# A change to a kernel

A Trainium2 kernel in Tile for eight cores. Each change is traced through the code before it is run; then its result is given, and at the end why.

## The inputs

From the reference program:

~~~python
kernel_name = 'mk_prb_d1_jaxref_r8_ec6bf3'
_drawn_inputs = setup_float32
def setup_float32(seed: int=0):
    np.random.seed(seed)
    _w = jnp.asarray
    def _L0_attn_setup():
        import jax, jax.numpy as jnp
        import numpy as np
        import math
        EMB = 128
        HEADS = 16
        B, S = (2, 256)
        key = jax.random.key(0)
        k_x, k_wq, k_bq, k_wu, k_bu = jax.random.split(key, 5)
        lim = 1.0 / math.sqrt(EMB)
        x = jax.random.normal(k_x, (B, S, EMB), dtype=jnp.float32)
        wq = jax.random.uniform(k_wq, (EMB, EMB), jnp.float32, -lim, lim)
        bq = jax.random.uniform(k_bq, (EMB,), jnp.float32, -lim, lim)
        wu = jax.random.uniform(k_wu, (EMB, EMB), jnp.float32, -lim, lim)
        bu = jax.random.uniform(k_bu, (EMB,), jnp.float32, -lim, lim)
        return {'x': x, 'wq': wq, 'bq': bq, 'wu': wu, 'bu': bu}
    _L0_attn_in = _L0_attn_setup()
    def _L0_ffn_setup():
        import jax, jax.numpy as jnp
        import numpy as np
        D_IN, D_HID = (128, 512)
        def _ternary(key, shape):
            return jax.random.randint(key, shape, -1, 2).astype(jnp.float32)
        def _tlin(x, w, s):
            return jnp.einsum('bsi,oi->bso', x, w) * s
        key = jax.random.key(0)
        ks = jax.random.split(key, 12)
        inv = lambda fan: 1.0 / np.sqrt(fan).astype(np.float32)
        return {'x': jax.random.normal(ks[0], (4, 256, D_IN), dtype=jnp.float32), 'w1_w': _ternary(ks[1], (D_HID, D_IN)), 'w1_s': jax.random.uniform(ks[2], (D_HID,), dtype=jnp.float32) * inv(D_IN), 'w2_w': _ternary(ks[3], (D_HID, D_IN)), 'w2_s': jax.random.uniform(ks[4], (D_HID,), dtype=jnp.float32) * inv(D_IN), 'h1_w': _ternary(ks[5], (D_HID, D_HID)), 'h1_s': jax.random.uniform(ks[6], (D_HID,), dtype=jnp.float32) * inv(D_HID), 'h2_w': _ternary(ks[7], (D_HID, D_HID)), 'h2_s': jax.random.uniform(ks[8], (D_HID,), dtype=jnp.float32) * inv(D_HID), 'w3_w': _ternary(ks[9], (D_IN, D_HID)), 'w3_s': jax.random.uniform(ks[10], (D_IN,), dtype=jnp.float32) * inv(D_HID)}
    _L0_ffn_in = _L0_ffn_setup()
    _d = {'L0_attn_x': _L0_attn_in['x'], 'L0_attn_wq': _L0_attn_in['wq'], 'L0_attn_bq': _L0_attn_in['bq'], 'L0_attn_wu': _L0_attn_in['wu'], 'L0_attn_bu': _L0_attn_in['bu'], 'L0_ffn_w1_w': _L0_ffn_in['w1_w'], 'L0_ffn_w1_s': _L0_ffn_in['w1_s'], 'L0_ffn_w2_w': _L0_ffn_in['w2_w'], 'L0_ffn_w2_s': _L0_ffn_in['w2_s'], 'L0_ffn_h1_w': _L0_ffn_in['h1_w'], 'L0_ffn_h1_s': _L0_ffn_in['h1_s'], 'L0_ffn_h2_w': _L0_ffn_in['h2_w'], 'L0_ffn_h2_s': _L0_ffn_in['h2_s'], 'L0_ffn_w3_w': _L0_ffn_in['w3_w'], 'L0_ffn_w3_s': _L0_ffn_in['w3_s']}
    _x0 = _d['L0_attn_x']
    _d['L0_attn_x'] = jax.random.normal(jax.random.fold_in(jax.random.key(0), 1), (32, 256, 128), dtype=_x0.dtype)
    del _x0
    return _d
def setup_float32(seed=0):
    import zlib
    import numpy as np
    out = dict(_drawn_inputs(seed))
    spreads = {}
    factors = {}
    for name, (base, spread) in spreads.items():
        noise = np.random.default_rng([zlib.crc32(name.encode()), seed]).standard_normal(out[name].shape)
        drawn = base * np.exp(spread * noise) if base else spread * noise
        out[name] = jnp.asarray(drawn.astype(out[name].dtype))
    for name, factor in factors.items():
        out[name] = (out[name] * factor).astype(out[name].dtype)
    return out
def setup_inputs():
    return {k: jnp.asarray(v).astype(jnp.bfloat16) for k, v in setup_float32(0).items()}
~~~

## The kernel

This version passes the check below.

~~~python
from contextlib import ExitStack
from concourse import mybir
from concourse.masks import make_identity
from concourse.replica_groups import get_cc_xor_peer_info
F32 = mybir.dt.float32
BF = mybir.dt.bfloat16
AF = mybir.ActivationFunctionType
OP = mybir.AluOpType
AX = mybir.AxisListType
ET = mybir.EngineType
def input_shard_spec():
    return {"L0_attn_x": (("core_a", "core_b", "hbm"), None, None)}
def kernel(tc, ins, outs):
    with ExitStack() as st:
        _body(tc, ins, outs, st)
def _body(tc, ins, outs, st):
    nc = tc.nc
    out = outs[0]
    x_d = ins["L0_attn_x"]
    sb = st.enter_context(tc.sbuf_pool(name="sb", bufs=1))
    pp = st.enter_context(tc.sbuf_pool(name="pp", bufs=3))
    early = st.enter_context(ExitStack())
    psS = early.enter_context(tc.psum_pool(name="psS", bufs=3))
    psM = early.enter_context(tc.psum_pool(name="psM", bufs=2))
    st.enter_context(tc.manual_schedule(engines={ET.PE, ET.Activation, ET.DVE, ET.SP, ET.Pool}))
    def sbt(name, shape, dt=BF):
        return sb.tile(shape, dt, name=name)
    def big():
        return psS.tile([128, 2, 512], F32, name="S")
    def bank():
        return psM.tile([128, 512], F32, name="M")
    cur = [None]
    evac = []
    def flush():
        for f in evac:
            f()
        evac.clear()
    def slot(first=False):
        if first or cur[0] is None:
            flush()
            cur[0] = bank()
            return cur[0][:, 0:256]
        return cur[0][:, 256:512]
    xs = sbt("xs", [128, 4, 2, 128])
    xv = x_d.rearrange("b (p a) e -> p b a e", a=2)
    nc.sync.dma_start(out=xs[:, 0:2], in_=xv[:, 0:2])
    nc.scalar.dma_start(out=xs[:, 2:4], in_=xv[:, 2:4])
    zz = sbt("zz", [128, 512])
    nc.vector.memset(zz[:], 0.0)
    bq4 = sbt("bq4", [128, 16])
    nc.vector.memset(bq4[:], 0.0)
    eps = sbt("eps", [128, 1], F32)
    nc.vector.memset(eps[:], 1e-5)
    scr = sbt("scr", [128, 2], F32)
    nc.scalar.activation(out=scr[:, 0:1], in_=eps[:], func=AF.Sqrt)
    wqz = sbt("wqz", [128, 16, 32])
    nc.vector.memset(wqz[:], 0.0)
    w1n = sbt("w1n", [128, 4, 128])
    nc.sync.dma_start(out=w1n[:], in_=ins["L0_ffn_w1_w"].rearrange("(p c) i -> p c i", c=4))
    wqn = sbt("wqn", [128, 128])
    nc.sync.dma_start(out=wqn[:], in_=ins["L0_attn_wq"][:, :])
    w2n = sbt("w2n", [128, 4, 128])
    nc.sync.dma_start(out=w2n[:], in_=ins["L0_ffn_w2_w"].rearrange("(p c) i -> p c i", c=4))
    sv2 = sbt("sv2", [128, 4])
    nc.sync.dma_start(out=sv2[:], in_=ins["L0_ffn_w2_s"].rearrange("(p c) -> p c", c=4))
    h1n = sbt("h1n", [128, 4, 512])
    nc.sync.dma_start(out=h1n[:], in_=ins["L0_ffn_h1_w"].rearrange("(c p) i -> p c i", c=4))
    def bload(name, n):
        t = sbt(name + "_b", [128, n])
        nc.sync.dma_start(out=t[:], in_=ins[name].rearrange("(o e) -> o e", o=1).to_broadcast([128, n]))
        return t
    h1b = bload("L0_ffn_h1_s", 512)
    wun = sbt("wun", [128, 128])
    nc.sync.dma_start(out=wun[:], in_=ins["L0_attn_wu"][:, :])
    h2n = sbt("h2n", [128, 4, 512])
    nc.sync.dma_start(out=h2n[:], in_=ins["L0_ffn_h2_w"].rearrange("(c p) i -> p c i", c=4))
    h2b = bload("L0_ffn_h2_s", 512)
    w3n = sbt("w3n", [128, 512])
    nc.sync.dma_start(out=w3n[:], in_=ins["L0_ffn_w3_w"][:, :])
    s3b = bload("L0_ffn_w3_s", 128)
    bub = bload("L0_attn_bu", 128)
    ident = sbt("ident", [128, 128])
    make_identity(nc, ident[:])
    I32 = sbt("I32", [128, 4, 8])
    nc.gpsimd.tensor_copy(I32[:], ident[:].rearrange("p (x q) -> p x q", x=4)[:, :, 0:8])
    sv1 = sbt("sv1", [128, 4])
    nc.gpsimd.dma_start(out=sv1[:], in_=ins["L0_ffn_w1_s"].rearrange("(p c) -> p c", c=4))
    bqT = ins["L0_attn_bq"].rearrange("(j d) -> d j", d=8)
    for r in range(4):
        nc.gpsimd.dma_start(out=bq4[32 * r:32 * r + 8, :], in_=bqT)
    w1s = sbt("w1s", [128, 4, 128])
    w2s = sbt("w2s", [128, 4, 128])
    for ws, wn, sv in ((w1s, w1n, sv1), (w2s, w2n, sv2)):
        nc.gpsimd.tensor_tensor(out=ws[:], in0=wn[:], in1=sv[:].rearrange("p (c o) -> p c o", o=1).to_broadcast([128, 4, 128]), op=OP.mult)
    Vsb = sbt("Vsb", [128, 16, 2, 4, 9])
    nc.gpsimd.memset(Vsb[:, :, :, :, 8:9], 1.0)
    wur = sbt("wur", [128, 2, 4, 2, 2, 8])
    wv = wun[:].rearrange("e (h b j d) -> e h j b d", h=2, b=4, j=2)
    for h in range(2):
        for jj in range(2):
            nc.gpsimd.tensor_copy(wur[:, jj, :, h], wv[:, h, jj].rearrange("e b (o d) -> e b o d", o=1).to_broadcast([128, 4, 2, 8]))
    resid = sbt("resid", [128, 8, 128], F32)
    res2 = sbt("res2", [128, 8, 128], F32)
    ones = sbt("ones", [128, 1])
    nc.gpsimd.memset(ones[:], 1.0)
    nc.gpsimd.tensor_tensor(out=resid[:], in0=xs[:].rearrange("p b a e -> p (b a) e"),
                            in1=bub[:].rearrange("p (o e) -> p o e", o=1).to_broadcast([128, 8, 128]), op=OP.add)
    wt = big()
    def warm(n):
        for _ in range(n):
            nc.tensor.matmul(wt[:, 0, :], lhsT=zz[:, 0:128], rhs=zz[:], start=True, stop=True, skip_group_check=True)
    st6 = sbt("st6", [128, 8, 6], F32)
    mv = sbt("mv", [128, 8, 2], F32)
    sd = sbt("sd", [128, 8], F32)
    rstd = sbt("rstd", [128, 8], F32)
    nb = sbt("nb", [128, 8], F32)
    xn = sbt("xn", [128, 8, 128])
    xT = sbt("xT", [128, 1024])
    w12T = sbt("w12T", [128, 8, 128])
    def stats(i):
        nc.vector.bn_stats(out=st6[:, i, :], in_=xs[:, i // 2, i % 2, :])
    def aggr(hf):
        for i in range(4 * hf, 4 * hf + 4):
            nc.vector.bn_aggr(out=mv[:, i, :], in_=st6[:, i, :])
    def rs(hf):
        s4 = slice(4 * hf, 4 * hf + 4)
        nc.vector.reciprocal(out=rstd[:, s4], in_=sd[:, s4])
        nc.vector.scalar_tensor_tensor(out=nb[:, s4], in0=mv[:, s4, 0], scalar=-1.0, in1=rstd[:, s4], op0=OP.mult, op1=OP.mult)
    def sq(hf):
        s4 = slice(4 * hf, 4 * hf + 4)
        nc.scalar.activation(out=sd[:, s4], in_=mv[:, s4, 1], func=AF.Sqrt, bias=eps[:, 0:1])
    def nrm_v(i):
        nc.vector.tensor_scalar(out=xn[:, i, :], in0=xs[:, i // 2, i % 2, :], scalar1=mv[:, i, 0:1],
                                scalar2=rstd[:, i:i + 1], op0=OP.subtract, op1=OP.mult)
    def nrm_a(i):
        nc.scalar.activation(out=xn[:, i, :], in_=xs[:, i // 2, i % 2, :], func=AF.Identity, scale=rstd[:, i:i + 1], bias=nb[:, i:i + 1])
    def tr_mm(tv, srcs):
        for q, sr in enumerate(srcs):
            nc.tensor.transpose(tv[:, q * 128:q * 128 + 128], sr, ident[:])
    def bf(ap):
        return ap.bitcast(BF)
    xb = bf(big()[:, 0, :])
    wb = bf(bank()[:])
    xc = bf(bank()[:])
    warm(8)
    tr_mm(xb[:, 0:128], [wqn[:]])
    warm(1)
    tr_mm(wb[:, 0:512], [w1s[:, c, :] for c in range(4)])
    for i in range(8):
        stats(i)
    aggr(0)
    aggr(1)
    nc.scalar.copy(wqz[:, :, 0:8], xb[:, 0:128].rearrange("p (j d) -> p j d", d=8))
    nc.scalar.activation(out=sd[:], in_=mv[:, :, 1], func=AF.Sqrt, bias=eps[:, 0:1])
    nc.scalar.activation(out=scr[:, 1:2], in_=eps[:], func=AF.Silu)
    nc.vector.reciprocal(out=rstd[:], in_=sd[:])
    nc.vector.scalar_tensor_tensor(out=nb[:], in0=mv[:, :, 0], scalar=-1.0, in1=rstd[:], op0=OP.mult, op1=OP.mult)
    for i in range(5):
        nrm_v(i)
    nc.scalar.copy(w12T[:, 0:4].rearrange("p c o -> p (c o)"), wb[:, 0:512])
    nrm_a(6)
    nrm_a(7)
    warm(2)
    tr_mm(xc[:, 0:512], [xn[:, i, :] for i in range(4)])
    nc.vector.tensor_copy(xT[:, 0:512], xc[:, 0:512])
    nrm_v(5)
    warm(2)
    KX = sbt("KX", [128, 16, 16, 16])
    sil = sbt("sil", [128, 4, 1024])
    hT = sbt("hT", [128, 4, 1024])
    def q_mm(pv, ph, j0, n, late=False):
        for jj in range(n):
            for r in range(4):
                nc.tensor.matmul(pv[32 * r:32 * r + 32, jj].rearrange("k y (a q) -> k y a q", a=2), lhsT=wqz[:, j0 + jj, :],
                                 rhs=xT[:, 256 * r:256 * r + 256].rearrange("k (a y q) -> k y a q", a=2, y=16)[:, 8 * ph:8 * ph + 8],
                                 start=True, stop=True, skip_group_check=True)
        def ev():
            nc.vector.tensor_tensor(out=KX[:, 8 * ph:8 * ph + 8, j0:j0 + n].rearrange("k y j q -> k j y q"), in0=pv,
                                    in1=bq4[:, j0:j0 + n].rearrange("k (j o q) -> k j o q", o=1, q=1).to_broadcast([128, n, 8, 16]), op=OP.add)
        if late:
            evac.append(ev)
        else:
            ev()
    def q_piece(jh):
        q_mm(big()[:].rearrange("k t (j y q) -> k (t j) y q", j=4, y=8), 0, 8 * jh, 8)
    def q_late(jq, first=False):
        q_mm(slot(first).rearrange("k (j y q) -> k j y q", j=2, y=8), 1, 2 * jq, 2, True)
    def a_piece(u, ps=None, later=False):
        hf, c = u // 4, u % 4
        ps = bank()[:] if ps is None else ps
        cs = slice(512 * hf, 512 * hf + 512)
        nc.tensor.matmul(ps, lhsT=w12T[:, c, :], rhs=xT[:, cs], start=True, stop=True, skip_group_check=True)
        ev = lambda: nc.scalar.activation(out=sil[:, c, cs], in_=ps, func=AF.Silu)
        if later:
            return ev
        ev()
    def b_piece(c, k, first=False):
        cs = slice(256 * k, 256 * k + 256)
        ps = slot(first)
        nc.tensor.matmul(ps, lhsT=w12T[:, 4 + c, :], rhs=xT[:, cs], start=True, stop=True, skip_group_check=True)
        def ev():
            nc.vector.tensor_tensor(out=hT[:, c, cs], in0=ps, in1=sil[:, c, cs], op=OP.mult)
        evac.append(ev)
    def v_piece(y4, first=False):
        ps = slot(first)
        for y in range(4):
            for h in range(2):
                o = (2 * y + h) * 32
                nc.tensor.matmul(ps[:, o:o + 32], lhsT=KX[:, y4 + y, 8 * h:8 * h + 8].rearrange("k j q -> k (j q)"),
                                 rhs=I32[:].rearrange("p x i -> p (x i)"), start=True, stop=True, skip_group_check=True)
        def ev():
            nc.vector.tensor_copy(Vsb[:, y4:y4 + 4, :, :, 0:8].rearrange("p y h x i -> p (y h x) i"),
                                  ps.rearrange("p (k i) -> p k i", i=8))
        evac.append(ev)
    SC = 1.0 / (128.0 ** 0.5)
    On = sbt("On", [128, 16, 2, 4, 8])
    OT = sbt("OT", [128, 2, 4, 16, 8])
    rec = sbt("rec", [128, 16, 8], F32)
    okm = sbt("okm", [128, 16, 8])
    pre = sbt("pre", [128, 4, 1024])
    g1 = sbt("g1", [128, 4, 1024])
    g2 = sbt("g2", [128, 4, 1024])
    Ps = {}
    nxt = [None]
    def idle(n, w=512):
        if nxt[0] is None:
            nxt[0] = big()
        for _ in range(n):
            nc.tensor.matmul(nxt[0][:, 0, 0:w], lhsT=zz[:, 0:128], rhs=zz[:, 0:w], start=True, stop=True, skip_group_check=True)
    def fill(y):
        Ss = [nxt[0] if nxt[0] is not None else big(), big()]
        nxt[0] = None
        for h in range(2):
            for r in range(4):
                nc.tensor.matmul(Ss[r // 2][:, r % 2, 256 * h:256 * h + 256],
                                 lhsT=KX[32 * r:32 * r + 32, y, 8 * h:8 * h + 8].rearrange("k j q -> k (j q)"),
                                 rhs=KX[32 * r:32 * r + 32, y].rearrange("k j q -> k (j q)"), start=True, stop=True, skip_group_check=True)
        P = pp.tile([128, 4, 2, 256], BF, name="P")
        Ps[y] = (P, Ss)
    def expo(y, rp):
        P, Ss = Ps[y]
        nc.scalar.activation(out=P[:, 2 * rp:2 * rp + 2].rearrange("p r h q -> p (r h q)"), in_=Ss[rp][:].rearrange("p r q -> p (r q)"),
                             func=AF.Exp, scale=SC)
    Oe = sbt("Oe", [128, 16, 72], F32)
    def av_mm(po, P, y):
        pov = po.rearrange("p (k i) -> p k i", i=9)
        for r in range(4):
            for hq in range(2):
                for h in range(2):
                    nc.tensor.matmul(pov[:, 4 * (r // 2) + 2 * hq + r % 2, :], lhsT=P[:, r, h, 128 * hq:128 * hq + 128],
                                     rhs=Vsb[:, y, h, r, :], start=h == 0, stop=h == 1, skip_group_check=True)
    def av(y):
        P, _ = Ps[y]
        flush()
        cur[0] = bank()
        av_mm(cur[0][:, 0:72], P, y)
        def ev():
            nc.vector.tensor_copy(Oe[:, y, :], cur[0][:, 0:72])
        evac.append(ev)
    def norm_a(y0, n, eng):
        pk = Oe[:, y0:y0 + n].rearrange("p y (k i) -> p (y k) i", i=9)
        rk = rec[:, y0:y0 + n].rearrange("p y k -> p (y k)")
        nc.vector.reciprocal(out=rk, in_=pk[:, :, 8])
        nc.vector.tensor_scalar(out=okm[:, y0:y0 + n].rearrange("p y k -> p (y k)"), in0=pk[:, :, 8], scalar1=1e30, scalar2=None, op0=OP.is_le)
        eng.tensor_tensor(out=On[:, y0:y0 + n].rearrange("p y h x d -> p (y h x) d"), in0=pk[:, :, 0:8],
                          in1=rk.rearrange("p (k o) -> p k o", o=1).to_broadcast([128, 8 * n, 8]), op=OP.mult)
    def norm_b(y0, n):
        for xh in range(2):
            nc.vector.transpose(out=OT[:, xh, :, y0:y0 + n].rearrange("p k y q -> p y k q"),
                                in_=On[:, y0:y0 + n, xh].rearrange("p y x d -> p y (x d)"))
    def h1_piece(k, co, first=False):
        cs = slice(256 * k, 256 * k + 256)
        ps = slot(first)
        for ci in range(4):
            nc.tensor.matmul(ps, lhsT=h1T[:, 4 * co + ci, :], rhs=hT[:, ci, cs], start=ci == 0, stop=ci == 3, skip_group_check=True)
        def ev():
            nc.vector.tensor_copy(pre[:, co, cs], ps)
        evac.append(ev)
    h1T = sbt("h1T", [128, 16, 128])
    h2T = sbt("h2T", [128, 16, 128])
    w3T = sbt("w3T", [128, 4, 128])
    WUZ = sbt("WUZ", [128, 2, 2, 128])
    mx = sbt("mx", [128, 2], F32)
    def w2_tr(first=False):
        tv = bf(slot(first))
        tr_mm(tv, [w2s[:, c, :] for c in range(4)])
        evac.append(lambda: nc.vector.tensor_copy(w12T[:, 4:8].rearrange("p c o -> p (c o)"), tv))
    def h2_tr(co, first=False):
        tv = bf(slot(first))
        tr_mm(tv, [h2n[:, co, 128 * ci:128 * ci + 128] for ci in range(4)])
        def ev():
            nc.vector.tensor_tensor(out=h2T[:, 4 * co:4 * co + 4], in0=tv.rearrange("p (c o) -> p c o", c=4),
                                    in1=h2b[:, 128 * co:128 * co + 128].rearrange("p (c o) -> p c o", c=1).to_broadcast([128, 4, 128]), op=OP.mult)
        evac.append(ev)
    def w3_tr(first=False):
        tv = bf(slot(first))
        tr_mm(tv, [w3n[:, 128 * ci:128 * ci + 128] for ci in range(4)])
        def ev():
            nc.vector.tensor_tensor(out=w3T[:], in0=tv.rearrange("p (c o) -> p c o", c=4),
                                    in1=s3b[:].rearrange("p (c o) -> p c o", c=1).to_broadcast([128, 4, 128]), op=OP.mult)
        evac.append(ev)
    wuT = sbt("wuT", [128, 2, 128])
    def wu_tr(first=False):
        ps = slot(first)
        for k in range(2):
            nc.tensor.matmul(ps[:, k * 128:k * 128 + 128], lhsT=wur[:, k].rearrange("e b h x d -> e (b h x d)"), rhs=ident[:],
                             start=True, stop=True, skip_group_check=True)
        def ev():
            nc.vector.tensor_copy(wuT[:], ps.rearrange("p (k e) -> p k e", k=2))
            for xq in range(2):
                nc.gpsimd.tensor_scalar(out=WUZ[:, :, xq, :], in0=wuT[:], scalar1=mx[:, xq:xq + 1], scalar2=None, op0=OP.mult)
        evac.append(ev)
    def wu_mm(As):
        for a, A in enumerate(As):
            for xh in range(2):
                for k in range(2):
                    nc.tensor.matmul(A[:, 256 * xh:256 * xh + 256], lhsT=OT[:, xh, 2 * k + a].rearrange("p y q -> p (y q)"),
                                     rhs=WUZ[:, k].rearrange("p x e -> p (x e)"), start=k == 0, stop=k == 1, skip_group_check=True)
            nc.vector.tensor_tensor(out=res2[:, a::2], in0=A[:].rearrange("p (x e) -> p x e", x=4), in1=resid[:, a::2], op=OP.add)
    ht = [None]
    def h1_tr(co):
        if co == 0:
            ht[0] = bf(big()[:].rearrange("p t q -> p (t q)"))
        tr_mm(ht[0][:, 512 * co:512 * co + 512], [h1n[:, co, :].rearrange("p (q c) -> p c q", c=4)[:, ci, :] for ci in range(4)])
    a_piece(0)
    a_piece(1)
    tr_mm(xb[:, 512:1024], [xn[:, i, :] for i in range(4, 8)])
    nc.vector.tensor_copy(xT[:, 512:1024], xb[:, 512:1024])
    a_piece(2)
    a_piece(3)
    ab = big()
    e4 = a_piece(4, ab[:, 0, :], True)
    e5 = a_piece(5, ab[:, 1, :], True)
    e4()
    e5()
    q_piece(0)
    q_piece(1)
    a_piece(6)
    a_piece(7)
    for co in range(4):
        h1_tr(co)
    nc.vector.tensor_tensor(out=h1T[:].rearrange("p (t c) o -> p t c o", t=4), in0=ht[0].rearrange("p (t c o) -> p t c o", t=4, c=4),
                            in1=h1b[:].rearrange("p (t c o) -> p t c o", t=4, c=1).to_broadcast([128, 4, 4, 128]), op=OP.mult)
    fill(0)
    v_piece(0, True)
    q_late(0)
    q_late(1, True)
    w2_tr()
    idle(3)
    flush()
    nc.vector.tensor_reduce(out=mx[:], in_=ident[:].rearrange("p (b x d) -> p x b d", b=8, x=2), axis=AX.XY, op=OP.add)
    def dummy(first=False):
        ps = slot(first)
        nc.tensor.matmul(ps, lhsT=zz[:, 0:128], rhs=zz[:, 0:256], start=True, stop=True, skip_group_check=True)
    L = lambda f, *a: (lambda first: f(*a, first))
    H = [L(h1_piece, n // 4, n % 4) for n in range(16)]
    B = [L(b_piece, n % 4, 1 + n // 4) for n in range(12)]
    Q = [L(q_late, n) for n in range(8)]
    T = [L(h2_tr, k) for k in range(4)]
    V = {k: L(v_piece, k) for k in (8, 12)}
    b0 = [L(b_piece, c, 0) for c in range(4)]
    jobs = [[b0[0], b0[1], b0[2], b0[3], Q[2], Q[3], L(v_piece, 4)], [B[0], H[0], B[1]], [B[2], H[1], Q[4]], [B[3], H[2]],
            [B[4], H[3], Q[5]], [B[5], B[6], Q[6]], [B[7], H[4], Q[7]], [B[8], H[5], V[8]], [B[9], H[6], wu_tr],
            [B[10], H[7]], [B[11], H[8], V[12]], [T[0], H[9]], [T[1], H[10]], [T[2], H[11]], [T[3]], [w3_tr]]
    def run_jobs(js):
        for i, j in enumerate(js):
            j(i % 2 == 1)
    JD = [0, 0, 0, 0, 1, 1, 1, 1, 1, 1, 1, 1, 1, 1, 2, 2]
    for y in range(16):
        expo(y, 0)
        expo(y, 1)
        if y + 1 < 16:
            if y:
                idle(JD[y])
            fill(y + 1)
        js = jobs[y]
        if y == 0:
            cur[0] = bank()
        else:
            av(y - 1)
        run_jobs(js)
        flush()
        if y and y % 4 == 0:
            norm_a(y - 4, 4, nc.gpsimd)
        if y > 4 and y % 4 == 2:
            norm_b(y - 6, 4)
    H[12](True)
    av(15)
    H[13](False)
    H[14](True)
    H[15](False)
    flush()
    norm_a(12, 4, nc.vector)
    norm_b(12, 4)
    early.close()
    psH = st.enter_context(tc.psum_pool(name="psH", bufs=3, reuse_waits="tile"))
    psY = st.enter_context(tc.psum_pool(name="psY", bufs=5, reuse_waits="tile"))
    def ybank():
        return psY.tile([128, 512], F32, name="Y")
    def cols(t, u):
        if u < 6:
            return t[:, :, 128 * u:128 * u + 128]
        return t[:, :, 768:1024].rearrange("p c (a q) -> p c a q", a=2)[:, :, :, 64 * (u - 6):64 * (u - 6) + 64]
    def gelu1(c0, n):
        nc.scalar.activation(out=g1[:, :, c0:c0 + n], in_=pre[:, :, c0:c0 + n], func=AF.Gelu)
    for c0, n in ((0, 128), (128, 128), (256, 256), (512, 256), (768, 256)):
        gelu1(c0, n)
    Hs = {}
    Ys = {}
    def h2_mm(u):
        H = Hs[u] = psH.tile([128, 512], F32, name="H")
        rhs = cols(g1, u)
        for co in range(4):
            for ci in range(4):
                o = H[:, 128 * co:128 * co + 128]
                nc.tensor.matmul(o if u < 6 else o.rearrange("p (a q) -> p a q", a=2), lhsT=h2T[:, 4 * co + ci, :], rhs=rhs[:, ci],
                                 start=ci == 0, stop=ci == 3, skip_group_check=True)
        iv = H[:].rearrange("p (c q) -> p c q", c=4) if u < 6 else H[:].rearrange("p (c a q) -> p c a q", c=4, a=2)
        nc.scalar.activation(out=cols(g2, u), in_=iv, func=AF.Gelu)
    def fin(k):
        Y = ybank()
        if k < 3:
            Ys[k] = Y[:, 0:256].rearrange("p (a e) -> p a e", a=2)
            lts = [cols(g2, 2 * k + a) for a in range(2)]
        else:
            q = 64 * (k - 3)
            Ys[k] = Y[q:q + 64, 0:256].rearrange("p (a e) -> p a e", a=2)
            lts = [cols(g2, k + 3)[:, :, a] for a in range(2)]
        for a in range(2):
            for ci in range(4):
                nc.tensor.matmul(Ys[k][:, a], lhsT=lts[a][:, ci], rhs=w3T[:, ci, :], start=ci == 0, stop=ci == 3, skip_group_check=True)
    sok = sbt("sok", [1, 1], F32)
    bad = sbt("bad", [1, 1], mybir.dt.int32)
    h2_mm(0)
    h2_mm(1)
    h2_mm(2)
    okp = ybank()
    nc.tensor.matmul(okp[0:1, 0:128], lhsT=ones[:], rhs=okm[:].rearrange("p y k -> p (y k)"), start=True, stop=True, skip_group_check=True)
    nc.vector.tensor_reduce(out=sok[:], in_=okp[0:1, 0:128], axis=AX.X, op=OP.min)
    nc.vector.tensor_scalar(out=bad[:], in0=sok[:], scalar1=127.5, scalar2=None, op0=OP.is_lt)
    wu_mm((ybank(), ybank()))
    h2_mm(3)
    fin(0)
    h2_mm(4)
    h2_mm(5)
    fin(1)
    h2_mm(6)
    fin(2)
    h2_mm(7)
    fin(3)
    fin(4)
    mrow = sbt("mrow", [128, 4, 2], F32)
    PF = sbt("PF", [128, 4, 2, 256])
    PT = sbt("PT", [128, 4, 2, 256])
    def exact():
        Z = [Hs[5], Hs[6], Hs[7]]
        for y in range(16):
            for r in range(4):
                S = Z[r % 3][:].rearrange("p (h q) -> p h q", h=2)
                m = mrow[:, r]
                for h in range(2):
                    nc.tensor.matmul(S[:, h], lhsT=KX[32 * r:32 * r + 32, y, 8 * h:8 * h + 8].rearrange("k j q -> k (j q)"),
                                     rhs=KX[32 * r:32 * r + 32, y].rearrange("k j q -> k (j q)"), start=True, stop=True, skip_group_check=True)
                nc.vector.tensor_reduce(out=m, in_=S, axis=AX.X, op=OP.max)
                nc.vector.tensor_scalar(out=m, in0=m, scalar1=-SC, scalar2=None, op0=OP.mult)
                for h in range(2):
                    nc.scalar.activation(out=PF[:, r, h], in_=S[:, h], func=AF.Exp, scale=SC, bias=m[:, h:h + 1])
            for t in range(2):
                tv = bf(Z[t][:])
                for r in range(2):
                    for hk in range(2):
                        for hq in range(2):
                            o = 512 * r + 256 * hk + 128 * hq
                            nc.tensor.transpose(tv[:, o:o + 128], PF[:, 2 * t + r, hq, 128 * hk:128 * hk + 128], ident[:])
                nc.vector.tensor_copy(PT[:, 2 * t:2 * t + 2].rearrange("p r h q -> p (r h q)"), tv)
            av_mm(Z[2][:, 0:72], PT, y)
            nc.vector.tensor_copy(Oe[:, y, :], Z[2][:, 0:72])
        norm_a(0, 16, nc.vector)
        norm_b(0, 16)
        wu_mm(Z[0:2])
    evs = [sbt("ev%d" % k, [128, 8, 256]) for k in range(4)]
    for e in evs:
        nc.gpsimd.memset(e[:, 1:8], 0.0)
    parts = [(0, 0, 128), (1, 0, 128), (2, 0, 128), (3, 0, 64), (3, 64, 64)]
    evk = [evs[b][q:q + n] for b, q, n in parts]
    ov = out.rearrange("(R b) (p a) e -> p R b (a e)", R=8, a=2)
    with tc.collective(replica_groups=[list(range(8))], shared_outs=[e[:] for e in evs], sems=5) as cc:
        cc.wait_entry_barrier(synchronizes=[e[:] for e in evs])
        unsafe = nc.values_load(bad[0:1, 0:1], min_val=0, max_val=1)
        with tc.If(unsafe > 0):
            exact()
        for k, (b, q, n) in enumerate(parts):
            nc.vector.tensor_tensor(out=evk[k][:, 0, :].rearrange("p (a e) -> p a e", a=2), in0=Ys[k], in1=res2[q:q + n, 2 * b:2 * b + 2], op=OP.add)
        for arm in tc.SwitchCoreId([ET.Pool, ET.SP], n=128):
            r = arm.logical % 8
            for k, (b, q, n) in enumerate(parts):
                if r == 0:
                    peers = [get_cc_xor_peer_info(arm.logical ^ i, i) for i in range(1, 8)]
                    cc.wait_inc(cc.sems[k], sum(bin(p.peer_dma_mask).count("1") for p in peers), acquire=[evk[k]])
                    nc.sync.dma_start(out=ov[q:q + n, :, b, :], in_=evk[k])
                else:
                    p = get_cc_xor_peer_info(arm.logical, r)
                    cc.remote_dma(evk[k][:, r, :], evk[k][:, 0, :], remote_sem=cc.sems[k], pid=p.peer_pid,
                                  routing_id=p.peer_routing_id, dma_engine_mask=p.peer_dma_mask)
~~~

## The check

Each version is built for the chip and then run in the instruction-level simulator with its race detector on. The run must end, and the outputs must be finite and agree with the reference within bounds. A version can fail by a data race, a semaphore race, a deadlock, NaN or inf, wrong values, a read of memory that it has not written, or a refusal by the build. The simulator fills memory that was never written with NaN and refuses most reads of bytes that still belong to an earlier tile. Tile gives a tile its slot at its first write; tiles of one tag take their slots in the order in which the code first writes them, while other ready work may be reordered; a deadlock over slots is found when the kernel is built. The race detector takes semaphore waits and drains, with what follows from them, as order. Queue order serves between TensorE's matmuls and transposes, except in the row-tile case below; on another engine it does not order a compute instruction's write after an earlier compute instruction's read, whatever the distance. It also counts as data races, when nothing orders them, two engines on one PSUM bank and 32-partition quadrant, reads included; two matmuls from different row tiles of one tiling mode into one bank and quadrant; and two Pool instructions in which different Q7 cores both read or both write the same 16 partitions, the cores being counted from each operand's start partition. A wait on an engine's compute instruction covers its earlier compute instructions. Most reads of SBUF or PSUM bytes last written under another tensor's name are refused, padding included.

## Change 1, to the kernel above

~~~diff
--- before.py
+++ after.py
@@ -18,6 +18,7 @@
     out = outs[0]
     x_d = ins["L0_attn_x"]
     sb = st.enter_context(tc.sbuf_pool(name="sb", bufs=1))
+    tp = st.enter_context(tc.sbuf_pool(name="tp", bufs=4))
     pp = st.enter_context(tc.sbuf_pool(name="pp", bufs=3))
     early = st.enter_context(ExitStack())
     psS = early.enter_context(tc.psum_pool(name="psS", bufs=3))
@@ -49,49 +50,92 @@
     nc.vector.memset(zz[:], 0.0)
     bq4 = sbt("bq4", [128, 16])
     nc.vector.memset(bq4[:], 0.0)
-    eps = sbt("eps", [128, 1], F32)
-    nc.vector.memset(eps[:], 1e-5)
     scr = sbt("scr", [128, 2], F32)
-    nc.scalar.activation(out=scr[:, 0:1], in_=eps[:], func=AF.Sqrt)
+    nc.vector.memset(scr[:], 0.0)
+    nc.scalar.activation(out=scr[:, 1:2], in_=scr[:, 0:1], func=AF.Exp)
     wqz = sbt("wqz", [128, 16, 32])
     nc.vector.memset(wqz[:], 0.0)
-    w1n = sbt("w1n", [128, 4, 128])
-    nc.sync.dma_start(out=w1n[:], in_=ins["L0_ffn_w1_w"].rearrange("(p c) i -> p c i", c=4))
     wqn = sbt("wqn", [128, 128])
     nc.sync.dma_start(out=wqn[:], in_=ins["L0_attn_wq"][:, :])
-    w2n = sbt("w2n", [128, 4, 128])
-    nc.sync.dma_start(out=w2n[:], in_=ins["L0_ffn_w2_w"].rearrange("(p c) i -> p c i", c=4))
-    sv2 = sbt("sv2", [128, 4])
-    nc.sync.dma_start(out=sv2[:], in_=ins["L0_ffn_w2_s"].rearrange("(p c) -> p c", c=4))
-    h1n = sbt("h1n", [128, 4, 512])
-    nc.sync.dma_start(out=h1n[:], in_=ins["L0_ffn_h1_w"].rearrange("(c p) i -> p c i", c=4))
+    srow = sbt("srow", [12, 128])
+    for i, n in enumerate(("w1", "w2", "h1")):
+        nc.scalar.dma_start(out=srow[4 * i:4 * i + 4, :], in_=ins["L0_ffn_%s_s" % n].rearrange("(c p) -> c p", p=128))
+    w1T = sbt("w1T", [128, 512])
+    w2T = sbt("w2T", [128, 512])
+    h1T = sbt("h1T", [128, 4, 512])
+    h2r = sbt("h2r", [128, 4, 512])
+    w3r = sbt("w3r", [128, 4, 128])
+    nc.sync.dma_start_transpose(out=w1T[:], in_=ins["L0_ffn_w1_w"][:, :])
+    nc.sync.dma_start_transpose(out=w2T[:], in_=ins["L0_ffn_w2_w"][:, :])
+    for t, n in ((h1T, "h1"), (h2r, "h2"), (w3r, "w3")):
+        for ci in range(4):
+            nc.sync.dma_start_transpose(out=t[:, ci, :], in_=ins["L0_ffn_%s_w" % n][:, 128 * ci:128 * ci + 128])
     def bload(name, n):
         t = sbt(name + "_b", [128, n])
         nc.sync.dma_start(out=t[:], in_=ins[name].rearrange("(o e) -> o e", o=1).to_broadcast([128, n]))
         return t
-    h1b = bload("L0_ffn_h1_s", 512)
+    bub = bload("L0_attn_bu", 128)
     wun = sbt("wun", [128, 128])
     nc.sync.dma_start(out=wun[:], in_=ins["L0_attn_wu"][:, :])
-    h2n = sbt("h2n", [128, 4, 512])
-    nc.sync.dma_start(out=h2n[:], in_=ins["L0_ffn_h2_w"].rearrange("(c p) i -> p c i", c=4))
     h2b = bload("L0_ffn_h2_s", 512)
-    w3n = sbt("w3n", [128, 512])
-    nc.sync.dma_start(out=w3n[:], in_=ins["L0_ffn_w3_w"][:, :])
     s3b = bload("L0_ffn_w3_s", 128)
-    bub = bload("L0_attn_bu", 128)
     ident = sbt("ident", [128, 128])
     make_identity(nc, ident[:])
     I32 = sbt("I32", [128, 4, 8])
     nc.gpsimd.tensor_copy(I32[:], ident[:].rearrange("p (x q) -> p x q", x=4)[:, :, 0:8])
-    sv1 = sbt("sv1", [128, 4])
-    nc.gpsimd.dma_start(out=sv1[:], in_=ins["L0_ffn_w1_s"].rearrange("(p c) -> p c", c=4))
     bqT = ins["L0_attn_bq"].rearrange("(j d) -> d j", d=8)
     for r in range(4):
         nc.gpsimd.dma_start(out=bq4[32 * r:32 * r + 8, :], in_=bqT)
-    w1s = sbt("w1s", [128, 4, 128])
-    w2s = sbt("w2s", [128, 4, 128])
-    for ws, wn, sv in ((w1s, w1n, sv1), (w2s, w2n, sv2)):
-        nc.gpsimd.tensor_tensor(out=ws[:], in0=wn[:], in1=sv[:].rearrange("p (c o) -> p c o", o=1).to_broadcast([128, 4, 128]), op=OP.mult)
+    wt = big()
+    def warm(n):
+        for _ in range(n):
+            nc.tensor.matmul(wt[:, 0, :], lhsT=zz[:, 0:128], rhs=zz[:], start=True, stop=True, skip_group_check=True)
+    st6 = sbt("st6", [128, 8, 6], F32)
+    mv = sbt("mv", [128, 8, 2], F32)
+    rstd = sbt("rstd", [128, 8], F32)
+    nb = sbt("nb", [128, 8], F32)
+    xn = sbt("xn", [128, 8, 128])
+    xT = sbt("xT", [128, 1024])
+    sT = sbt("sT", [128, 12], F32)
+    s1h = sbt("s1h", [128, 4], F32)
+    s12 = sbt("s12", [128, 4], F32)
+    def stats(i):
+        nc.vector.bn_stats(out=st6[:, i, :], in_=xs[:, i // 2, i % 2, :])
+    def nrm_v(i):
+        nc.vector.tensor_scalar(out=xn[:, i, :], in0=xs[:, i // 2, i % 2, :], scalar1=mv[:, i, 0:1],
+                                scalar2=rstd[:, i:i + 1], op0=OP.subtract, op1=OP.mult)
+    def nrm_a(i):
+        nc.scalar.activation(out=xn[:, i, :], in_=xs[:, i // 2, i % 2, :], func=AF.Identity, scale=rstd[:, i:i + 1], bias=nb[:, i:i + 1])
+    def tr_mm(tv, srcs):
+        for q, sr in enumerate(srcs):
+            nc.tensor.transpose(tv[:, q * 128:q * 128 + 128], sr, ident[:])
+    def bf(ap):
+        return ap.bitcast(BF)
+    xb = bf(big()[:, 0, :])
+    xc = bf(bank()[:])
+    warm(8)
+    tr_mm(xb[:, 0:128], [wqn[:]])
+    nc.tensor.transpose(xb[:, 128:140], srow[:], ident[0:12, 0:12])
+    nc.scalar.copy(wqz[:, :, 0:8], xb[:, 0:128].rearrange("p (j d) -> p j d", d=8))
+    for i in range(8):
+        stats(i)
+    for i in range(8):
+        nc.vector.bn_aggr(out=mv[:, i, :], in_=st6[:, i, :])
+    nc.gpsimd.tensor_scalar(out=rstd[:], in0=mv[:, :, 1], scalar1=1e-5, scalar2=-0.5, op0=OP.add, op1=OP.pow)
+    nc.vector.scalar_tensor_tensor(out=nb[:], in0=mv[:, :, 0], scalar=-1.0, in1=rstd[:], op0=OP.mult, op1=OP.mult)
+    for i in range(5):
+        nrm_v(i)
+    for i in range(5, 8):
+        nrm_a(i)
+    warm(3)
+    tr_mm(xc[:, 0:512], [xn[:, i, :] for i in range(4)])
+    nc.vector.tensor_copy(xT[:, 0:512], xc[:, 0:512])
+    warm(1)
+    tr_mm(xb[:, 512:1024], [xn[:, i, :] for i in range(4, 8)])
+    nc.vector.tensor_copy(xT[:, 512:1024], xb[:, 512:1024])
+    nc.vector.tensor_copy(sT[:], xb[:, 128:140])
+    nc.vector.tensor_scalar(out=s1h[:], in0=sT[:, 0:4], scalar1=0.5, scalar2=None, op0=OP.mult)
+    nc.vector.tensor_tensor(out=s12[:], in0=s1h[:], in1=sT[:, 4:8], op=OP.mult)
     Vsb = sbt("Vsb", [128, 16, 2, 4, 9])
     nc.gpsimd.memset(Vsb[:, :, :, :, 8:9], 1.0)
     wur = sbt("wur", [128, 2, 4, 2, 2, 8])
@@ -105,101 +149,48 @@
     nc.gpsimd.memset(ones[:], 1.0)
     nc.gpsimd.tensor_tensor(out=resid[:], in0=xs[:].rearrange("p b a e -> p (b a) e"),
                             in1=bub[:].rearrange("p (o e) -> p o e", o=1).to_broadcast([128, 8, 128]), op=OP.add)
-    wt = big()
-    def warm(n):
-        for _ in range(n):
-            nc.tensor.matmul(wt[:, 0, :], lhsT=zz[:, 0:128], rhs=zz[:], start=True, stop=True, skip_group_check=True)
-    st6 = sbt("st6", [128, 8, 6], F32)
-    mv = sbt("mv", [128, 8, 2], F32)
-    sd = sbt("sd", [128, 8], F32)
-    rstd = sbt("rstd", [128, 8], F32)
-    nb = sbt("nb", [128, 8], F32)
-    xn = sbt("xn", [128, 8, 128])
-    xT = sbt("xT", [128, 1024])
-    w12T = sbt("w12T", [128, 8, 128])
-    def stats(i):
-        nc.vector.bn_stats(out=st6[:, i, :], in_=xs[:, i // 2, i % 2, :])
-    def aggr(hf):
-        for i in range(4 * hf, 4 * hf + 4):
-            nc.vector.bn_aggr(out=mv[:, i, :], in_=st6[:, i, :])
-    def rs(hf):
-        s4 = slice(4 * hf, 4 * hf + 4)
-        nc.vector.reciprocal(out=rstd[:, s4], in_=sd[:, s4])
-        nc.vector.scalar_tensor_tensor(out=nb[:, s4], in0=mv[:, s4, 0], scalar=-1.0, in1=rstd[:, s4], op0=OP.mult, op1=OP.mult)
-    def sq(hf):
-        s4 = slice(4 * hf, 4 * hf + 4)
-        nc.scalar.activation(out=sd[:, s4], in_=mv[:, s4, 1], func=AF.Sqrt, bias=eps[:, 0:1])
-    def nrm_v(i):
-        nc.vector.tensor_scalar(out=xn[:, i, :], in0=xs[:, i // 2, i % 2, :], scalar1=mv[:, i, 0:1],
-                                scalar2=rstd[:, i:i + 1], op0=OP.subtract, op1=OP.mult)
-    def nrm_a(i):
-        nc.scalar.activation(out=xn[:, i, :], in_=xs[:, i // 2, i % 2, :], func=AF.Identity, scale=rstd[:, i:i + 1], bias=nb[:, i:i + 1])
-    def tr_mm(tv, srcs):
-        for q, sr in enumerate(srcs):
-            nc.tensor.transpose(tv[:, q * 128:q * 128 + 128], sr, ident[:])
-    def bf(ap):
-        return ap.bitcast(BF)
-    xb = bf(big()[:, 0, :])
-    wb = bf(bank()[:])
-    xc = bf(bank()[:])
-    warm(8)
-    tr_mm(xb[:, 0:128], [wqn[:]])
-    warm(1)
-    tr_mm(wb[:, 0:512], [w1s[:, c, :] for c in range(4)])
-    for i in range(8):
-        stats(i)
-    aggr(0)
-    aggr(1)
-    nc.scalar.copy(wqz[:, :, 0:8], xb[:, 0:128].rearrange("p (j d) -> p j d", d=8))
-    nc.scalar.activation(out=sd[:], in_=mv[:, :, 1], func=AF.Sqrt, bias=eps[:, 0:1])
-    nc.scalar.activation(out=scr[:, 1:2], in_=eps[:], func=AF.Silu)
-    nc.vector.reciprocal(out=rstd[:], in_=sd[:])
-    nc.vector.scalar_tensor_tensor(out=nb[:], in0=mv[:, :, 0], scalar=-1.0, in1=rstd[:], op0=OP.mult, op1=OP.mult)
-    for i in range(5):
-        nrm_v(i)
-    nc.scalar.copy(w12T[:, 0:4].rearrange("p c o -> p (c o)"), wb[:, 0:512])
-    nrm_a(6)
-    nrm_a(7)
-    warm(2)
-    tr_mm(xc[:, 0:512], [xn[:, i, :] for i in range(4)])
-    nc.vector.tensor_copy(xT[:, 0:512], xc[:, 0:512])
-    nrm_v(5)
-    warm(2)
+    h2T = sbt("h2T", [128, 4, 512])
+    w3T = sbt("w3T", [128, 4, 128])
+    for ci in range(4):
+        nc.gpsimd.tensor_tensor(out=h2T[:, ci], in0=h2r[:, ci], in1=h2b[:], op=OP.mult)
+    nc.gpsimd.tensor_tensor(out=w3T[:], in0=w3r[:], in1=s3b[:].rearrange("p (o e) -> p o e", o=1).to_broadcast([128, 4, 128]), op=OP.mult)
     KX = sbt("KX", [128, 16, 16, 16])
     sil = sbt("sil", [128, 4, 1024])
     hT = sbt("hT", [128, 4, 1024])
-    def q_mm(pv, ph, j0, n, late=False):
+    def q_mm(pv, y0, ny, j0, n, late=False):
         for jj in range(n):
             for r in range(4):
                 nc.tensor.matmul(pv[32 * r:32 * r + 32, jj].rearrange("k y (a q) -> k y a q", a=2), lhsT=wqz[:, j0 + jj, :],
-                                 rhs=xT[:, 256 * r:256 * r + 256].rearrange("k (a y q) -> k y a q", a=2, y=16)[:, 8 * ph:8 * ph + 8],
+                                 rhs=xT[:, 256 * r:256 * r + 256].rearrange("k (a y q) -> k y a q", a=2, y=16)[:, y0:y0 + ny],
                                  start=True, stop=True, skip_group_check=True)
         def ev():
-            nc.vector.tensor_tensor(out=KX[:, 8 * ph:8 * ph + 8, j0:j0 + n].rearrange("k y j q -> k j y q"), in0=pv,
-                                    in1=bq4[:, j0:j0 + n].rearrange("k (j o q) -> k j o q", o=1, q=1).to_broadcast([128, n, 8, 16]), op=OP.add)
+            nc.vector.tensor_tensor(out=KX[:, y0:y0 + ny, j0:j0 + n].rearrange("k y j q -> k j y q"), in0=pv,
+                                    in1=bq4[:, j0:j0 + n].rearrange("k (j o q) -> k j o q", o=1, q=1).to_broadcast([128, n, ny, 16]), op=OP.add)
         if late:
             evac.append(ev)
         else:
             ev()
-    def q_piece(jh):
-        q_mm(big()[:].rearrange("k t (j y q) -> k (t j) y q", j=4, y=8), 0, 8 * jh, 8)
-    def q_late(jq, first=False):
-        q_mm(slot(first).rearrange("k (j y q) -> k j y q", j=2, y=8), 1, 2 * jq, 2, True)
-    def a_piece(u, ps=None, later=False):
+    def q_late(y0, ny, j0, nj, first=False):
+        q_mm(slot(first).rearrange("k (j y q) -> k j y q", j=nj, y=ny), y0, ny, j0, nj, True)
+    def a_piece(u, ps=None):
         hf, c = u // 4, u % 4
-        ps = bank()[:] if ps is None else ps
         cs = slice(512 * hf, 512 * hf + 512)
-        nc.tensor.matmul(ps, lhsT=w12T[:, c, :], rhs=xT[:, cs], start=True, stop=True, skip_group_check=True)
-        ev = lambda: nc.scalar.activation(out=sil[:, c, cs], in_=ps, func=AF.Silu)
-        if later:
-            return ev
-        ev()
+        if ps is None:
+            flush()
+            ps = bank()[:]
+        nc.tensor.matmul(ps, lhsT=w1T[:, 128 * c:128 * c + 128], rhs=xT[:, cs], start=True, stop=True, skip_group_check=True)
+        th = tp.tile([128, 512], F32, name="th")
+        def act():
+            nc.scalar.activation(out=th[:], in_=ps, func=AF.Tanh, scale=s1h[:, c:c + 1])
+        def ev():
+            nc.vector.scalar_tensor_tensor(out=sil[:, c, cs], in0=th[:], scalar=1.0, in1=ps, op0=OP.add, op1=OP.mult)
+        return act, ev
     def b_piece(c, k, first=False):
         cs = slice(256 * k, 256 * k + 256)
         ps = slot(first)
-        nc.tensor.matmul(ps, lhsT=w12T[:, 4 + c, :], rhs=xT[:, cs], start=True, stop=True, skip_group_check=True)
-        def ev():
-            nc.vector.tensor_tensor(out=hT[:, c, cs], in0=ps, in1=sil[:, c, cs], op=OP.mult)
+        nc.tensor.matmul(ps, lhsT=w2T[:, 128 * c:128 * c + 128], rhs=xT[:, cs], start=True, stop=True, skip_group_check=True)
+        def ev():
+            nc.vector.scalar_tensor_tensor(out=hT[:, c, cs], in0=ps, scalar=s12[:, c:c + 1], in1=sil[:, c, cs], op0=OP.mult, op1=OP.mult)
         evac.append(ev)
     def v_piece(y4, first=False):
         ps = slot(first)
@@ -272,33 +263,12 @@
         cs = slice(256 * k, 256 * k + 256)
         ps = slot(first)
         for ci in range(4):
-            nc.tensor.matmul(ps, lhsT=h1T[:, 4 * co + ci, :], rhs=hT[:, ci, cs], start=ci == 0, stop=ci == 3, skip_group_check=True)
-        def ev():
-            nc.vector.tensor_copy(pre[:, co, cs], ps)
+            nc.tensor.matmul(ps, lhsT=h1T[:, ci, 128 * co:128 * co + 128], rhs=hT[:, ci, cs], start=ci == 0, stop=ci == 3, skip_group_check=True)
+        def ev():
+            nc.vector.tensor_scalar(out=pre[:, co, cs], in0=ps, scalar1=sT[:, 8 + co:9 + co], scalar2=None, op0=OP.mult)
         evac.append(ev)
-    h1T = sbt("h1T", [128, 16, 128])
-    h2T = sbt("h2T", [128, 16, 128])
-    w3T = sbt("w3T", [128, 4, 128])
     WUZ = sbt("WUZ", [128, 2, 2, 128])
     mx = sbt("mx", [128, 2], F32)
-    def w2_tr(first=False):
-        tv = bf(slot(first))
-        tr_mm(tv, [w2s[:, c, :] for c in range(4)])
-        evac.append(lambda: nc.vector.tensor_copy(w12T[:, 4:8].rearrange("p c o -> p (c o)"), tv))
-    def h2_tr(co, first=False):
-        tv = bf(slot(first))
-        tr_mm(tv, [h2n[:, co, 128 * ci:128 * ci + 128] for ci in range(4)])
-        def ev():
-            nc.vector.tensor_tensor(out=h2T[:, 4 * co:4 * co + 4], in0=tv.rearrange("p (c o) -> p c o", c=4),
-                                    in1=h2b[:, 128 * co:128 * co + 128].rearrange("p (c o) -> p c o", c=1).to_broadcast([128, 4, 128]), op=OP.mult)
-        evac.append(ev)
-    def w3_tr(first=False):
-        tv = bf(slot(first))
-        tr_mm(tv, [w3n[:, 128 * ci:128 * ci + 128] for ci in range(4)])
-        def ev():
-            nc.vector.tensor_tensor(out=w3T[:], in0=tv.rearrange("p (c o) -> p c o", c=4),
-                                    in1=s3b[:].rearrange("p (c o) -> p c o", c=1).to_broadcast([128, 4, 128]), op=OP.mult)
-        evac.append(ev)
     wuT = sbt("wuT", [128, 2, 128])
     def wu_tr(first=False):
         ps = slot(first)
@@ -317,68 +287,43 @@
                     nc.tensor.matmul(A[:, 256 * xh:256 * xh + 256], lhsT=OT[:, xh, 2 * k + a].rearrange("p y q -> p (y q)"),
                                      rhs=WUZ[:, k].rearrange("p x e -> p (x e)"), start=k == 0, stop=k == 1, skip_group_check=True)
             nc.vector.tensor_tensor(out=res2[:, a::2], in0=A[:].rearrange("p (x e) -> p x e", x=4), in1=resid[:, a::2], op=OP.add)
-    ht = [None]
-    def h1_tr(co):
-        if co == 0:
-            ht[0] = bf(big()[:].rearrange("p t q -> p (t q)"))
-        tr_mm(ht[0][:, 512 * co:512 * co + 512], [h1n[:, co, :].rearrange("p (q c) -> p c q", c=4)[:, ci, :] for ci in range(4)])
-    a_piece(0)
-    a_piece(1)
-    tr_mm(xb[:, 512:1024], [xn[:, i, :] for i in range(4, 8)])
-    nc.vector.tensor_copy(xT[:, 512:1024], xb[:, 512:1024])
-    a_piece(2)
-    a_piece(3)
+    a0, a1 = a_piece(0), a_piece(1)
+    q_mm(big()[:].rearrange("k t (j y q) -> k (t j) y q", j=8, y=4), 0, 4, 0, 16)
     ab = big()
-    e4 = a_piece(4, ab[:, 0, :], True)
-    e5 = a_piece(5, ab[:, 1, :], True)
-    e4()
-    e5()
-    q_piece(0)
-    q_piece(1)
-    a_piece(6)
-    a_piece(7)
-    for co in range(4):
-        h1_tr(co)
-    nc.vector.tensor_tensor(out=h1T[:].rearrange("p (t c) o -> p t c o", t=4), in0=ht[0].rearrange("p (t c o) -> p t c o", t=4, c=4),
-                            in1=h1b[:].rearrange("p (t c o) -> p t c o", t=4, c=1).to_broadcast([128, 4, 4, 128]), op=OP.mult)
+    a2, a3 = a_piece(2, ab[:, 0, :]), a_piece(3, ab[:, 1, :])
+    for act, _ in (a0, a1, a2, a3):
+        act()
     fill(0)
-    v_piece(0, True)
-    q_late(0)
-    q_late(1, True)
-    w2_tr()
-    idle(3)
-    flush()
+    for _, ev in (a2, a3, a0, a1):
+        ev()
     nc.vector.tensor_reduce(out=mx[:], in_=ident[:].rearrange("p (b x d) -> p x b d", b=8, x=2), axis=AX.XY, op=OP.add)
-    def dummy(first=False):
-        ps = slot(first)
-        nc.tensor.matmul(ps, lhsT=zz[:, 0:128], rhs=zz[:, 0:256], start=True, stop=True, skip_group_check=True)
     L = lambda f, *a: (lambda first: f(*a, first))
     H = [L(h1_piece, n // 4, n % 4) for n in range(16)]
-    B = [L(b_piece, n % 4, 1 + n // 4) for n in range(12)]
-    Q = [L(q_late, n) for n in range(8)]
-    T = [L(h2_tr, k) for k in range(4)]
-    V = {k: L(v_piece, k) for k in (8, 12)}
-    b0 = [L(b_piece, c, 0) for c in range(4)]
-    jobs = [[b0[0], b0[1], b0[2], b0[3], Q[2], Q[3], L(v_piece, 4)], [B[0], H[0], B[1]], [B[2], H[1], Q[4]], [B[3], H[2]],
-            [B[4], H[3], Q[5]], [B[5], B[6], Q[6]], [B[7], H[4], Q[7]], [B[8], H[5], V[8]], [B[9], H[6], wu_tr],
-            [B[10], H[7]], [B[11], H[8], V[12]], [T[0], H[9]], [T[1], H[10]], [T[2], H[11]], [T[3]], [w3_tr]]
+    B = [L(b_piece, n % 4, n // 4) for n in range(16)]
+    QA = [L(q_late, 4, 4, 4 * n, 4) for n in range(4)]
+    QB = [L(q_late, 8, 8, 2 * n, 2) for n in range(8)]
+    V = [L(v_piece, 4 * k) for k in range(4)]
+    jobs = [[V[0], B[0], B[1], B[2]], [B[3], QA[0], QA[1], QA[2]], [QA[3], V[1], H[0]], [QB[0], QB[1], H[1]], [QB[2], QB[3], H[2]],
+            [QB[4], QB[5], H[3]], [QB[6], QB[7], B[4]], [B[5], B[6], B[7], V[2]], [H[4], B[8]], [H[5], B[9]], [H[6], B[10], V[3]],
+            [H[7], B[11]], [H[8], wu_tr, B[12]], [H[9], B[13]], [H[10], B[14]], [H[11], B[15]]]
+    heads = {2: 4, 3: 5, 4: 6, 5: 7}
     def run_jobs(js):
         for i, j in enumerate(js):
             j(i % 2 == 1)
-    JD = [0, 0, 0, 0, 1, 1, 1, 1, 1, 1, 1, 1, 1, 1, 2, 2]
     for y in range(16):
         expo(y, 0)
         expo(y, 1)
+        if y in heads:
+            act, ev = a_piece(heads[y])
+            act()
+            evac.append(ev)
         if y + 1 < 16:
-            if y:
-                idle(JD[y])
             fill(y + 1)
-        js = jobs[y]
         if y == 0:
             cur[0] = bank()
         else:
             av(y - 1)
-        run_jobs(js)
+        run_jobs(jobs[y])
         flush()
         if y and y % 4 == 0:
             norm_a(y - 4, 4, nc.gpsimd)
@@ -413,7 +358,7 @@
         for co in range(4):
             for ci in range(4):
                 o = H[:, 128 * co:128 * co + 128]
-                nc.tensor.matmul(o if u < 6 else o.rearrange("p (a q) -> p a q", a=2), lhsT=h2T[:, 4 * co + ci, :], rhs=rhs[:, ci],
+                nc.tensor.matmul(o if u < 6 else o.rearrange("p (a q) -> p a q", a=2), lhsT=h2T[:, ci, 128 * co:128 * co + 128], rhs=rhs[:, ci],
                                  start=ci == 0, stop=ci == 3, skip_group_check=True)
         iv = H[:].rearrange("p (c q) -> p c q", c=4) if u < 6 else H[:].rearrange("p (c a q) -> p c a q", c=4, a=2)
         nc.scalar.activation(out=cols(g2, u), in_=iv, func=AF.Gelu)
~~~

### Trace

1. The hunks in order.
- New pool `tp` (bufs=4), tag `th`, [128,512] F32.
- `eps` and the Sqrt warm-up go; `scr` is zeroed and feeds an Exp. Plain weight loads become 14 `dma_start_transpose` on SP into `w1T, w2T, h1T, h2r, w3r`. `srow` [12,128] is loaded on the ACT queue and transposed into `xb[:, 128:140]`. `rstd` comes from a Pool `tensor_scalar` with `op1=OP.pow`. New `sT, s1h, s12`. Bank `wb` goes.
- `h2T`, `w3T` are scaled on Pool. `q_mm` takes `y0, ny`. `a_piece` uses Tanh and returns `act, ev`. `b_piece` applies `s12`.
- `h1_piece` indexes `h1T[:, ci, 128*co:]` and scales by `sT`; `w2_tr, h2_tr, w3_tr` go.
- New prologue, `jobs`, `heads`; `idle` calls go.
- `h2_mm` indexes the new `h2T`.

2. Transposing DMAs. The Trainium skill, page "DMA: Bandwidth & Descriptors", requires HWDGE, an SBUF destination, a 2-byte dtype and a partition count that is a multiple of 16, and warns of two transposing streams in flight together. All 14 come from `nc.sync`, in bf16, into 128 partitions: one stream. `w1_w` [512,128] gives `w1T[i, o]`; `h1_w[:, 128ci:+128]` gives `h1T[i, ci, o]`; `w3_w` [128,128] blocks give `w3r[i, ci, o]`. The remote DMAs at the end read `evk`, which depends on `Ys`, hence on `w3T` and `h2T`, so the transposes have landed by then.

3. Index consistency. Hidden unit is now `128c + p` throughout: `srow[4i+c, p] = s[128c+p]`, so `sT[p, 4i+c]` matches `w1T[:, 128c:]` as lhsT. `hT[:, ci]` holds units `128ci+p`, as the rows of `h1T[:, ci]` do. `sT[:, 8+co]` scales output unit `128co+p`. `h2b` scales the free axis `o` of `h2r`, `s3b` that of `w3r`. Algebra: with `u = ps`, silu(s1·u) = s1·u·(1+tanh(s1·u/2))/2; `sil = (th+1)·u`, and `s12 = 0.5·s1·s2` supplies the rest. The formula agrees.

4. The `srow` transpose. Input 12 partitions, identity `ident[0:12, 0:12]`, output 128 partitions × 12 bf16 from element 128: byte 256, even length, so each pair fills an aligned word. It lands in `xb`'s bank next to the `wqn` transpose, which used all 128 rows and so another tiling mode. `sT` is read before the `xb` slot is reused, at `ab`. ACT reads `xb[:, 0:128]` and DVE reads the same bank later; both go through one tile, which Tile serialises.

5. Early PSUM slots. psS (3 slots) first writes: `wt` S0, `xb` S1, q tile S2, `ab` S0, `fill(0)` `Ss[0]` S1, `Ss[1]` S2. `Ss[1]` needs the q tile's DVE add, issued at once. `fill(1)` `Ss[0]` needs `ab`, released by `a2, a3` evs, which come first on DVE after their acts. psM: `xc` M0, `a0` M1, `a1` M0, released by their evs before loop trip 0. `th` tiles a0..a3 take four slots, released by the same evs. The q tile view is `(t j)`=16, y=4, q=16: 64 floats per j, 8 j per bank. Slots close.

6. Order of `KX` writers against readers. `KX[:, 0:4]` precedes `fill(0..3)`. `fill(4)` is issued at y=3; `QA[0..2]` run at y=1, `QA[3]` at y=2. `V[1]` reads `KX[:, 4:8]` at y=2 with `first=True`, so `slot` flushes `QA[3]`'s ev before the matmuls. `fill(8)` is at y=7; `QB[7]` at y=6. `V[2]` at y=7 precedes `av(8)` at y=9, `V[3]` at y=10 precedes `av(12)`. `sil[:, :, 512:]` is written at y=2..5, read from `B[8]` at y=8. `H[4]` follows `B[7]`, `H[8]` follows `B[11]`, `H[12]` follows `B[15]`. Every reader has its writer earlier in the code.

7. psM across loop trips. y=0: bank A (`V[0]` upper), flush, bank B (`B[0], B[1]`... index 1 `first`, index 2 upper), index 3 flush and a new bank. y=2: `a_piece(4)` takes a bank; `act` runs, `ev` is queued; `av(1)` flushes it before taking the other bank; `V[1]` flushes av's ev, then takes the first again. av's `ev` reads `cur[0]` at flush time, and `slot` flushes before reassigning, so it names the right bank. No allocation waits on a later DVE instruction, so no cycle forms.

8. Activation sets. Tanh and Exp share one set according to the Trainium skill, page "ScalarE: Activation LUTs", and the compiler places loads in any case. `scale=s1h[:, c:c+1]` is an F32 pointer in SBUF. `scalar_tensor_tensor` has one PSUM tensor input in both `a_piece` and `b_piece`, with SBUF operands starting at partition 0.

9. Pool neighbours. The new Pool instructions cover 128 partitions from partition 0, so each core keeps its own 16. `h2T[:, ci]` writes are disjoint; `h2r`, `h2b`, `s3b` are DMA-written with waits from Tile. `wu_tr`'s Pool reads are unchanged.

10. The `rstd` line: `nc.gpsimd.tensor_scalar(out=rstd[:], in0=mv[:, :, 1], scalar1=1e-5, scalar2=-0.5, op0=OP.add, op1=OP.pow)`. Operands are SBUF F32, stride 2 floats, legal for Pool. Is `pow` an ALU op that Pool's `tensor_scalar` accepts? The Trainium skill does not say. Its advice for a reciprocal square root is a VectorE reciprocal with a ScalarE Sqrt, the form this change removes, and it lists transcendentals as ScalarE work. Mathematically (var+1e-5)^-0.5 is right, and variance is near 1. This suspicion stays open: the instruction is the one new opcode-engine pairing with no supporting line.

11. Removed waits. Without `idle`, `nxt[0]` stays None and `fill` takes two fresh tiles. At y, `fill(y+1)` `Ss[0]` takes the slot of `Ss[1]` of y-1 and `Ss[1]` that of `Ss[0]` of y, both read by `expo` already issued on ACT. Row tiles r write distinct banks `[r//2][r%2]`. Does row tile 2 of `fill(y+1)` writing a bank last written by row tile 0 of `fill(y)` have order? The slot wait on ACT's `expo(y, 0)`, which waited on those matmuls, gives it. For `fill(0)`: `Ss[0]` follows DVE's read of `xb`, `Ss[1]` DVE's read of the q tile.

12. Space. Removed: `w1n, w2n, w1s, w2s, w12T, h1n, h2n, w3n, h1b` about 16 KiB; added `tp` 8 KiB, `w1T, w2T, h2r, w3r` 7 KiB. No growth.

13. Weighing. Indices, slot order and writer-before-reader all close on printed lines. What remains is acceptance at build: `pow` on Pool first, then the [512,128] transposing DMAs and the 12-row TensorE transpose. A refusal would be met before any simulation and on every schedule. The `pow` instruction has no line that closes it, and it stands against the skill's stated route for this function, so a build refusal is forecast as somewhat more likely than a pass. If the build accepts it, steps 3 to 7 point to correct output.

Verdict before the run: the build refuses it (chance of passing: 40 in 100).

### Result

The version was refused by the build.

~~~text
AssertionError: tensor_scalar on nc.gpsimd: op0=add and op1=pow must each be one of bypass, add, subtract, mult, max, min, is_equal, is_gt, is_ge, is_le, is_lt, the Pool engine's TENSOR_SCALAR op set (neuron-cc: NCC_IXCG966 "Instruction engine check failed (Pool)"; a bit-vector op pair is a Vector-engine-only form there, NCC_IBIR766). not_equal and the bit-vector ops run on nc.vector.tensor_scalar; divide, pow, mod and abs_max on neither engine's tensor_scalar
~~~

## Trying a fix

Step 10 named it: the `rstd` line gives `nc.gpsimd.tensor_scalar` `op1=OP.pow`, and the message allows `pow` in neither engine's `tensor_scalar`. Root and reciprocal can be separate: `AF.Sqrt` on ScalarE, `reciprocal` on VectorE, valid for any variance. No other printed line uses `pow`.

~~~diff
--- before.py
+++ after.py
@@ -122,5 +122,8 @@
     for i in range(8):
         nc.vector.bn_aggr(out=mv[:, i, :], in_=st6[:, i, :])
-    nc.gpsimd.tensor_scalar(out=rstd[:], in0=mv[:, :, 1], scalar1=1e-5, scalar2=-0.5, op0=OP.add, op1=OP.pow)
+    sd = sbt("sd", [128, 8], F32)
+    nc.vector.tensor_scalar(out=sd[:], in0=mv[:, :, 1], scalar1=1e-5, scalar2=None, op0=OP.add)
+    nc.scalar.activation(out=sd[:], in_=sd[:], func=AF.Sqrt)
+    nc.vector.reciprocal(out=rstd[:], in_=sd[:])
     nc.vector.scalar_tensor_tensor(out=nb[:], in0=mv[:, :, 0], scalar=-1.0, in1=rstd[:], op0=OP.mult, op1=OP.mult)
     for i in range(5):
~~~

The add, the root and the reciprocal are forms the passing kernel already used, and `sd` costs 32 bytes per partition. ScalarE waits for one VectorE result and VectorE for one back, with no cycle. The Sqrt set brings back a table switch. The transposing DMAs and the `srow` transpose stand before the refused line, so their calls were accepted; later build stages, space and the race detector remain the risk. Chance of passing: 77 in 100.

The patched version passed the check.

The run confirms that the patched version builds and passes; it was not run on a chip. The patch cures the fault for the check and keeps the rest of the change. It gives up the Sqrt-free prologue: ScalarE needs the Sqrt set again, and `rstd` crosses from VectorE to ScalarE and back. The forecast's "forms the passing kernel already used" is false for the add: that kernel added 1e-5 through the `bias` of the activation.

## Why change 1 failed

Both ops of a Pool `tensor_scalar` must come from that instruction's own op set on that engine; the rule comes from the message. The kernel before the change kept to it: its one printed Pool `tensor_scalar`, in `wu_tr`, uses `mult` alone, and for `rstd` the root was an activation function and the reciprocal an instruction of its own. Moving the refused line to `nc.vector` unchanged would not have helped (not run).

On a chip. The build refuses this version, so no program exists and nothing reaches a chip.

The trace in hindsight. Step 10 decided it: it isolated `op1=OP.pow` on Pool but left legality open, and the message settles it. Step 11 holds: `Ss[1]` of `fill(y+1)` takes the slot of `Ss[0]` of `fill(y)`, so row tile 2 writes the bank that row tile 0 last wrote, and the ordering through `expo(y, 0)` stands. Step 12 holds too: the removed tiles it lists sum to 16 KiB a partition, the added ones to 15 KiB, and `h1T` and `h2T` keep their size. Step 4 is false in placing the reuse of the `xb` slot at `ab`: in the rotation of step 5, `ab` takes the slot of `wt`, and the `xb` slot goes to `Ss[0]` of `fill(0)`. The copy into `sT` precedes both, so the slip changes nothing. The forms that step 13 doubted besides, the transposing DMAs and the 12-row transpose, are unchanged in the patched version, which builds and passes in the simulator, so neither was a fault for the check.

To carry over. When a change adds a `tensor_scalar`, moves it to another engine or gives it another op, as here in place of a ScalarE `Sqrt` and a VectorE reciprocal, check each of `op0` and `op1` against the op set of that instruction on that engine: `pow`, divide, mod and abs_max are refused on `tensor_scalar` of both Pool and Vector.
